# A change to a kernel

A Trainium2 kernel in raw Bass. Each change is traced through the code before it is run; then its result is given, and at the end why.

## The inputs

From the reference program:

~~~python
kernel_name = 'mk_adj_resnorm_d4_adj_r2_b09a2d'
~~~

The reference program's inputs, by name, type and shape:

~~~text
x: float32 [1354, 128]
adj: float32 [1354, 1354]
L0_gnn_Wq: float32 [1024, 128]
L0_gnn_Wk: float32 [1024, 128]
L0_gnn_Wv: float32 [1024, 128]
L0_gnn_Wo: float32 [128, 1024]
L1_gnn_W: float32 [128, 128]
L1_gnn_b: float32 [128]
L2_gnn_kernel: float32 [128, 128]
L2_gnn_bias: float32 [128]
L3_gnn_v_node_feats: float32 [4096, 128]
L3_gnn_uv_W1: float32 [128, 128]
L3_gnn_uv_b1: float32 [128]
L3_gnn_uv_W2: float32 [128, 128]
L3_gnn_uv_b2: float32 [128]
L3_gnn_uv_W3: float32 [128, 128]
L3_gnn_uv_b3: float32 [128]
L3_gnn_vu_W1: float32 [128, 128]
L3_gnn_vu_b1: float32 [128]
L3_gnn_vu_W2: float32 [128, 128]
L3_gnn_vu_b2: float32 [128]
L3_gnn_vu_W3: float32 [128, 128]
L3_gnn_vu_b3: float32 [128]
~~~

## The kernel

This version passes the check below. Parts that the changes do not touch are left out, as marked.

~~~python
from contextlib import ExitStack
import concourse.bass as bass
from concourse import mybir
F32 = mybir.dt.float32
BF16 = mybir.dt.bfloat16
ALU = mybir.AluOpType
ACT = mybir.ActivationFunctionType
AX = mybir.AxisListType
N = 1354
D = 128
H = 8
P = 128
T = -(-N // P)
NPAD = T * P
KROWS = -(-N // T)
NKEYS = [KROWS if t < N - T * (KROWS - 1) else KROWS - 1 for t in range(T)]
RP = [min(P, N - P * i) for i in range(T)]
G = N * D
SCALE = float(D) ** -0.5
EPS = 1e-5
HG = 4
NG = D // HG
CW = [452, 452, 450]
C0 = [0, 452, 904]
MW = 452
M0 = [0, 451, 902]
# ... lines 27 to 33 stand in the diff
MAXROWS = ZROWS + PARTS
ALLROWS = MAXROWS + PARTS
V1 = H + 1
RING = 6
# ... lines 38 to 57 stand in the diff
PROPS = [("x", (0,), "silu"), ("out", (0,), "silu"), ("x", (1,), "relu"),
         ("x", UV, "leaky"), ("out", VU, "leaky"), ("out", UV, "leaky"), ("out", VU, "leaky"), ("out", UV, "leaky")]
# ... lines 60 to 62 left out
def build(nc, x, adj, wqkv, wo, weights, biases, out):
    ctx = ExitStack()
    with ctx:
        def sem(name):
            return ctx.enter_context(nc.semaphore(name))
        def sb(name, shape, dt):
# ... lines 69 to 87 stand in the diff
        avg = sb("avg", [P, P], F32)
        EBSZ = MULS * 452
        QSZ, KSZ = 2 * HG * NPAD // 2, 2 * HG * N // 2
        RSZ = RING * HG * 452
        arena = sb("arena", [P, EBSZ + QSZ + KSZ + RSZ], F32)
        EB0, Q0, K0, R0 = 0, EBSZ, EBSZ + QSZ, EBSZ + QSZ + KSZ
        def carve(at, shape, rows=P, dt=F32):
            size = 1
            for n in shape:
                size *= n
            words = size if dt == F32 else size // 2
            v = arena[0:rows, at:at + words]
            if dt != F32:
                v = v.bitcast(dt)
            if len(shape) == 1:
                return v
            names = "abcd"[: len(shape)]
            return v.rearrange(f"p ({' '.join(names)}) -> p {' '.join(names)}",
                               **{k: n for k, n in zip(names, shape)})
        ebias = carve(EB0, [MULS, 452])
        q_sb = carve(Q0, [2, HG, NPAD], P, BF16)
        k_sb = carve(K0, [2, HG, N], P, BF16)
        ring = carve(R0, [RING, HG, 452])
        x_nat = carve(EB0, [T, D])
# ... lines 112 to 122 stand in the diff
        rsum = [carve(at + P * i, [P]) for i in range(2)]; at += 2 * P
        z_sb = carve(at, [N]); at += N
        mid = [carve(at + N * i, [N]) for i in range(2)]; at += 2 * N
        leak = carve(at, [N]); at += N
        out_sb = carve(at, [NPAD]); at += NPAD
# ... lines 128 to 138 stand in the diff
        wt_ready = sem("wt_ready")
        wt_read = sem("wt_read")
# ... lines 141 to 152 left out
        brow_step = sem("brow_step")
        brow_copied = sem("brow_copied")
        bb_ready = sem("bb_ready")
        eb_sum = sem("eb_sum")
        eb_ready = sem("eb_ready")
# ... lines 158 to 164 stand in the diff
        split_step = sem("split_step")
        st_ready = sem("st_ready")
        exps_done = sem("exps_done")
        adds_done = sem("adds_done")
        sbexp_done = sem("sbexp_done")
        mults_done = sem("mults_done")
# ... lines 171 to 176 stand in the diff
        ot_ready = sem("ot_ready")
        ot_read = sem("ot_read")
# ... lines 179 to 195 left out
        block = ctx.enter_context(nc.Block())
        N_ADJ = 3
# ... lines 198 to 215 stand in the diff
                sp.dma_start(adj_nat[i % 2][0:RP[i], 0:N], adj[P * i:P * i + RP[i], :]).then_inc(adj_loaded[i % 2], 16)
            for i in range(2):
                load_adj(i)
            for i in range(T):
                r = RP[i]
# ... lines 221 to 232 left out
            def load_qk(g, par):
                for b in range(PARTS):
                    sp.dma_start(q_sb[24 * b:24 * b + 24, par, :, 0:N],
                                 qk_parts[0].rearrange("k h g -> (k h) g")[:, bass.ds(g * (HG * N), HG * N)]
                                 .rearrange("r (a n) -> r a n", a=HG)).then_inc(qk_loaded[par], 16)
                    for a in range(PARTS):
                        sp.dma_start(k_sb[24 * b + 8 * a:24 * b + 8 * a + 8, par, :, :].rearrange("r a n -> r (a n)"),
                                     qk_parts[1, b, :, bass.ds(g * (HG * N), HG * N)]).then_inc(qk_loaded[par], 16)
            def load_v(g, par):
                src = v_rows[bass.ds(g * (HG * N * V1), HG * N * V1)].rearrange("(a m) -> a m", a=HG)
                full = (KROWS - 1) * T * V1
# ... lines 244 to 253 stand in the diff
                    sp.dma_start(att[:, bass.ds(g * (HG * N) + (a * N + C0[c]), CW[c])],
                                 o_sb[32 * a:32 * a + V1, q % 2, 0:CW[c]]).then_inc(o_stored[q % 2], 16)
            sp.wait_ge(fill, 4)
# ... lines 257 to 259 left out
            load_v(1, 1)
            for i in range(2, T):
# ... lines 262 to 281 stand in the diff
                store(g, NC * par + 2, 2, it * (2 * NC) + (NC * par + 3))
                if more_qk:
                    sp.wait_ge(pv_done, it * (2 * STEPS) + STEPS * (par + 1))
                    load_v(g + 2, par)
            with sp.Fori(0, NG // 2 - 1) as it:
                group(it, 0, True, True)
                group(it, 1, True, True)
            group(NG // 2 - 1, 0, False, True)
# ... lines 290 to 300 stand in the diff
            sp.dma_start(out[full:N, :], nat[KROWS - 1:KROWS, 0, :]).then_inc(out_stored, 16)
            sp.wait_ge(out_stored, 32)
        @block.gpsimd
        def _(pool):
            nc.gpsimd.memset(ident[:], 0.0).then_inc(s_ident, 1)
            pool.wait_ge(s_ident, 1)
            nc.gpsimd.affine_select(out=ident[:], in_=ident[:], compare_op=ALU.not_equal, fill=1.0, base=0,
                                    pattern=[[-1, P]], channel_multiplier=1).then_inc(s_ident, 1)
            for e in range(2 * T):
                r = RP[e // 2]
                pool.wait_ge(rem1_ready, e + 1)
                nc.gpsimd.tensor_copy(parts[e % 2][0:r, 1, :], rem[e % 2][0:r, :]).then_inc(part2_ready, 1)
# ... lines 313 to 320 stand in the diff
                for u in range(2 * STEPS):
                    if kind(u) == MUL:
# ... lines 323 to 338 stand in the diff
                    s = 3 * i + w
                    src = ps[0:r, 2 * (s % 4):2 * (s % 4) + 2, :].rearrange("p b n -> p (b n)")
# ... lines 341 to 356 left out
            for i in range(T):
                for b, (t0, nt) in enumerate(TB):
                    n = N_ADJ * i + b
                    act.wait_ge(adjt_ready, n + 1)
                    nc.scalar.activation(adjT[0:KROWS, t0:t0 + nt, P * i:P * i + RP[i]],
                                         ps[0:KROWS, n % 6, :].rearrange("p (t n) -> p t n", n=P)[:, 0:nt, 0:RP[i]],
                                         ACT.Copy).then_inc(adjt_read, 1)
            for m in range(MULS):
                act.wait_ge(eb_sum, m + 1)
                s = [s for s in range(STEPS) if kind(s) == MUL][m]
                e = ebias[0:NKEYS[s % T], m, 0:CW[s // T]]
# ... lines 368 to 389 stand in the diff
                act.wait_ge(o_stored[q % 2], it * (64 * NC) + (64 * (q // 2) + 16))
                nc.scalar.activation(o_sb[0:96 + V1, q % 2, 0:CW[q % NC]], ps[0:96 + V1, PV_BANK, 0:CW[q % NC]],
                                     ACT.Copy).then_inc(o_copied, 1)
# ... lines 393 to 396 left out
            def body(it, last):
                for xx in range(2 * STEPS):
# ... lines 399 to 401 left out
                    if u < 2 * STEPS or not last:
                        exps(it, u)
                    if u - 1 < 2 * STEPS or not last:
                        sbexps(it, u - 1)
# ... lines 406 to 411 stand in the diff
                    act.wait_ge(ot_ready, n + 1)
                    nc.scalar.activation(oT[:, 4 * b:4 * b + 4, P * i:P * i + RP[i]],
                                         ps[:, n % 6, :].rearrange("p (h n) -> p h n", n=P)[:, :, 0:RP[i]],
                                         ACT.Copy).then_inc(ot_read, 1)
            def norm(k):
                def std(c):
                    act.wait_ge(var_ready, NC * k + c + 1)
                    nc.scalar.activation(sq[:, C0[c]:C0[c] + CW[c]], ps[:, 7, 0:CW[c]], ACT.Sqrt, bias=epst[:]).then_inc(std_ready, 1)
# ... lines 420 to 455 left out
        def _(dve):
            def third(e):
                r = RP[e // 2]
                dve.wait_ge(part2_ready, e + 1)
                nc.vector.tensor_tensor(parts[e % 2][0:r, 2, :], rem[e % 2][0:r, :], parts[e % 2][0:r, 1, :],
                                        ALU.subtract).then_inc(part3_ready, 1)
            nc.vector.memset(v_out[0][:, :, H:V1], 1.0)
# ... lines 463 to 470 stand in the diff
            nc.vector.memset(k_sb[96:128, :, :, :], 1.0).then_inc(fill, 1)
# ... lines 472 to 480 stand in the diff
                dve.wait_ge(proj_read, 3 * i + w + 1)
                nc.vector.tensor_tensor(rem[e % 2][0:r, :], rem[e % 2][0:r, :], parts[e % 2][0:r, 0, :],
                                        ALU.subtract).then_inc(rem1_ready, 1)
# ... lines 484 to 486 left out
            nc.vector.memset(negmax[:], 0.0).then_inc(pv_clear, 1)
            dve.wait_ge(pv_clear, 1)
            for i in range(T):
                dve.wait_ge(adj_loaded[i % 2], 16 * (i // 2 + 1))
# ... lines 491 to 504 stand in the diff
                c, t = divmod(s, T)
                dve.wait_ge(bb_ready, c + 1)
                nc.vector.scalar_tensor_tensor(out=ebias[0:NKEYS[t], m, 0:CW[c]], in0=adjT[0:NKEYS[t], t, C0[c]:C0[c] + CW[c]],
# ... lines 508 to 574 stand in the diff
                o = o_nat[i % 3]
                if i >= 2:
                    dve.wait_ge(on_ready, i - 1)
                nc.vector.reciprocal(rsum[i % 2][0:r, :], o[0:r, H, :]).then_inc(rsum_ready, 1)
                dve.wait_ge(rsum_ready, i + 1)
                nc.vector.tensor_tensor(o[0:r, 0:H, :], o[0:r, 0:H, :], rsum[i % 2][0:r, :].unsqueeze(1).to_broadcast([r, H, P]),
                                        ALU.mult).then_inc(on_ready, 1)
            def norm(k, layer_chunk):
# ... lines 583 to 588 left out
                for c in range(NC):
                    cs = slice(C0[c], C0[c] + CW[c])
                    y = layer_chunk(c)
                    nc.vector.tensor_tensor(z_sb[:, cs], y, xT[:, cs], ALU.add).then_inc(z_ready, 1)
                for c in range(NC):
                    cs = slice(C0[c], C0[c] + CW[c])
                    dve.wait_ge(mean_ready, NC * k + c + 1)
                    nc.vector.tensor_tensor(cen[:, cs], z_sb[:, cs], ps[:, 5 + c % 2, 0:CW[c]], ALU.subtract).then_inc(cen_ready, 1)
                for c in range(NC):
                    close(c)
            def projected(c):
# ... lines 600 to 606 stand in the diff
            for k, (src, layers, fn) in enumerate(PROPS):
                for st, c in wave(len(layers)):
# ... lines 609 to 611 left out
                    if fn == "leaky":
                        cs = slice(C0[c], C0[c] + CW[c])
                        dst = out_sb if st == len(layers) else mid[st - 1]
                        dve.wait_ge(act_done, dense)
                        nc.vector.scalar_tensor_tensor(out=dst[:, cs], in0=leak[:, cs], scalar=0.01, in1=leak[:, cs],
                                                       op0=ALU.mult, op1=ALU.max).then_inc(leaky_done, 1)
                        lk += 1
                if k in NORM_AFTER:
# ... lines 620 to 622 left out
                    norm(NORM_AFTER[k], lambda c: out_sb[:, C0[c]:C0[c] + CW[c]])
# ... lines 624 to 661 stand in the diff
                    if n >= 6:
                        pe.wait_ge(adjt_read, n - 5)
                    for t in range(t0, t0 + nt):
                        last = nc.tensor.transpose(ps[0:KROWS, n % 6, P * (t - t0):P * (t - t0) + RP[i]], cols[:, t, :],
                                                   ident[0:RP[i], 0:RP[i]])
                    last.then_inc(adjt_ready, 1)
            pe.wait_ge(bmax_ready, T)
            nc.tensor.transpose(ps[:, 6, 0:P], negmax[:], ident[:]).then_inc(brow_ready, 1)
            pe.wait_ge(brow_copied, 16 * PARTS * (1 + 2 * HG))
            pe.wait_ge(adjt_read, N_ADJ * T)
# ... lines 672 to 719 stand in the diff
                    pe.wait_ge(v_loaded[par], it * 32 + 32)
                if t == 0:
                    pe.wait_ge(o_copied, it * (2 * NC) + (u // T + 1))
# ... lines 723 to 761 stand in the diff
                        pe.wait_ge(ot_read, n - 5)
                    for h in range(4):
                        last = nc.tensor.transpose(ps[:, n % 6, P * h:P * h + RP[i]], o_nat[i % 3][0:RP[i], 4 * b + h, :],
# ... lines 765 to 770 stand in the diff
                    last = nc.tensor.matmul(dst, woT[:, h, :], oT[:, h, C0[c]:C0[c] + CW[c]], start=(h == 0), stop=(h == H - 1))
                last.then_inc(y_ready, 1)
# ... lines 773 to 786 left out
            def naturals(k, src):
                cols = src[:, 0:T * KROWS].rearrange("p (m t) -> p t m", t=T)
                for b, (t0, nt) in enumerate(TB):
                    for t in range(t0, t0 + nt):
                        last = nc.tensor.transpose(ps[0:KROWS, 5 + b, P * (t - t0):P * (t - t0) + D], cols[:, t, :], ident[:])
# ... lines 792 to 796 left out
            for k, (src, layers, fn) in enumerate(PROPS):
# ... lines 798 to 804 left out
                for st, c in wave(len(layers)):
                    cs = slice(C0[c], C0[c] + CW[c])
                    if st == 0:
                        if k and c == 0:
                            pe.wait_ge(agg_read, NC * k)
                        for t in range(T):
                            if c == 0 and t in (0, 4, 8):
                                pe.wait_ge(nat_read, NC * k + t // 4 + 1)
                            last = nc.tensor.matmul(ps[:, c, 0:CW[c]], nat[0:KROWS, t, :], adjT[0:KROWS, t, cs],
# ... lines 814 to 833 left out
    before = sum(NC * len(layers) for _, layers, _ in PROPS[:k])
# ... lines 835 to 846 left out
_WEIGHTS = ["L1_gnn_W", "L2_gnn_kernel"] + [f"L3_gnn_{d}_W{i}" for d in ("uv", "vu") for i in (1, 2, 3)]
_BIASES = ["L1_gnn_b", "L2_gnn_bias"] + [f"L3_gnn_{d}_b{i}" for d in ("uv", "vu") for i in (1, 2, 3)]
def kernel(**inputs):
# ... lines 850 to 854 left out
    def arg(name):
        a = np.ascontiguousarray(inputs[name])
        arrays["in_" + name] = a
        return nc.dram_tensor("in_" + name, a.shape, mybir.dt.from_np(a.dtype), kind="ExternalInput").ap()
    x, adj = arg("x"), arg("adj")
    wqkv = [arg("L0_gnn_W" + n) for n in "qkv"]
    wo = arg("L0_gnn_Wo")
    weights = [arg(n) for n in _WEIGHTS]
    biases = [arg(n) for n in _BIASES]
# ... lines 864 to 867 left out
~~~

## The check

Each version is built for the chip and then run in the instruction-level simulator with its race detector on. The run must end, and the outputs must be finite and agree with the reference within bounds. A version can fail by a data race, a semaphore race, a deadlock, NaN or inf, wrong values, a read of memory that it has not written, or a refusal by the build. The simulator fills memory that was never written with NaN and refuses most reads of bytes that still belong to an earlier tile. The race detector takes semaphore waits and drains, with what follows from them, as order. Queue order serves between TensorE's matmuls and transposes, except in the row-tile case below; on another engine it does not order a compute instruction's write after an earlier compute instruction's read, whatever the distance. It also counts as data races, when nothing orders them, two engines on one PSUM bank and 32-partition quadrant, reads included; two matmuls from different row tiles of one tiling mode into one bank and quadrant; and two Pool instructions in which different Q7 cores both read or both write the same 16 partitions, the cores being counted from each operand's start partition. A wait on an engine's compute instruction covers its earlier compute instructions. Most reads of SBUF or PSUM bytes last written under another tensor's name are refused, padding included.

## Change 1, to the kernel above

~~~diff
--- before.py
+++ after.py
@@ -27,7 +27,8 @@
 NC = len(CW)
 STEPS = NC * T
 PAIRS = HG * T * NC // 2
-SLOTS = PAIRS + 1
+BATCHES = [(0, 4), (4, 4), (8, T - 8)]
+SLOTS = PAIRS + len(BATCHES)
 PARTS = 3
 SROWS = PARTS * PARTS * H
 ZROWS = 96
@@ -38,20 +39,55 @@
 LAG = 4
 ACT_LEAD = RING
 DVE_LEAD = RING
-S_FIRST, S_LAST = 2, 30
-ADD, MUL = "a", "m"
-KIND = "".join(ADD if s in (0, 1, 4, 7, 10, 13, 16, 19, 22, 26, 31, 32) else MUL for s in range(STEPS))
-PAIRS_AT = [0] * STEPS
-for _s in range(S_FIRST, S_LAST + 1):
-    _n = S_LAST + 1 - S_FIRST
-    PAIRS_AT[_s] = (_s + 1 - S_FIRST) * PAIRS // _n - (_s - S_FIRST) * PAIRS // _n
-PAIR_FROM = [sum(PAIRS_AT[:s]) for s in range(STEPS)]
+AHEAD = 17
+ADD, MUL, PE = "a", "m", "p"
+KIND = "mammamammammammamammammammamammam"
+assert len(KIND) == STEPS
+A_PAIRS, P_PAIRS = 0, 4
+STEP_PAIRS = {ADD: A_PAIRS, PE: P_PAIRS}
+_fixed = sum(STEP_PAIRS.get(x, 0) for x in KIND)
+_rest = PAIRS - _fixed
+_muls = KIND.count(MUL)
+PAIRS_IN = []
+for _s, _k in enumerate(KIND):
+    _m = KIND[:_s].count(MUL)
+    PAIRS_IN.append(STEP_PAIRS[_k] if _k != MUL else (_m + 1) * _rest // _muls - _m * _rest // _muls)
+PASS_PAIRS = [PAIRS_IN[(w - AHEAD) % STEPS] for w in range(STEPS)]
+PAIR_FROM = [sum(PASS_PAIRS[:w]) for w in range(STEPS + 1)]
+BATCH_END = [next(w for w in range(STEPS) if 2 * PAIR_FROM[w] >= (i + n) * HG * NC) for i, n in BATCHES[:-1]] + [STEPS]
 ADDS = KIND.count(ADD)
+EXPS = STEPS - ADDS
 MULS = KIND.count(MUL)
+PLANS = {ADD: ["0123V", "01P23V", "0P12P3V"], MUL: ["0123V", "01P23V", "0P12P3V", "0P1P2P3V", "0P1P2P3PV"],
+         PE: ["0123V", "01P23V", "0P12P3V", "0P1P2P3V", "0P1P2P3PV"]}
+def slot_of(z):
+    g, w = divmod(z, STEPS)
+    return 0 if z == 0 else SLOTS * g + PAIR_FROM[w] + sum(w > e for e in [0] + BATCH_END[:-1]) - 1
+def batch_before(z):
+    g, w = divmod(z, STEPS)
+    if z and w == 0:
+        return len(BATCHES) * g - 1
+    return len(BATCHES) * g + BATCH_END.index(w) if w in BATCH_END else None
+def plan(u, maxing):
+    p = 9
+    items = []
+    for x in PLANS[kind(u)][PAIRS_IN[u % STEPS]]:
+        if x != "P":
+            items.append(x)
+        elif maxing:
+            p += 1
+            items.append(p)
+    return items
 def adds_before(u):
     return u // STEPS * ADDS + KIND[: u % STEPS].count(ADD)
 def muls_before(u):
     return u // STEPS * MULS + KIND[: u % STEPS].count(MUL)
+def exps_before(u):
+    return u // STEPS * (STEPS - ADDS) + (u % STEPS - KIND[: u % STEPS].count(ADD))
+def slot(u):
+    return u % (2 * STEPS) % RING
+def last_user(u):
+    return next(v for v in range(u - 1, u - 2 * RING - 1, -1) if slot(v) == slot(u))
 def kind(u):
     return KIND[u % STEPS]
 UV, VU = (2, 3, 4), (5, 6, 7)
@@ -69,19 +105,17 @@
             return ctx.enter_context(nc.sbuf_tensor(name, shape, dt))
         qk_parts = nc.dram_tensor("qk_parts", [2, PARTS, H, G], BF16, kind="Internal").ap()
         v_rows = nc.dram_tensor("v_rows", [G * V1], F32, kind="Internal").ap()
+        x_cols = nc.dram_tensor("x_cols", [D, N], F32, kind="Internal").ap()
         att = nc.dram_tensor("att", [V1, G], F32, kind="Internal").ap()
         adjT = sb("adjT", [P, T, N], F32)
-        xT = sb("xT", [P, NPAD], F32)
-        woT = sb("woT", [P, H, D], F32)
-        wts = sb("wts", [P, 8, D], F32)
-        bia = sb("bia", [P, 8], F32)
         ident = sb("ident", [P, P], F32)
+        ident2 = sb("ident2", [P, P], F32)
         v_sb = sb("v_sb", [P, 2, HG, T * V1], F32)
-        o_sb = sb("o_sb", [P, 2, 512], F32)
+        o_sb = sb("o_sb", [P, 2, 452], F32)
         maxes = sb("maxes", [P, 2 * PAIRS], F32)
         negmax = sb("negmax", [P, P], F32)
-        rowrem = sb("rowrem", [HG * T, P], F32)
-        rowparts = sb("rowparts", [HG * T, PARTS, P], BF16)
+        rowrem = sb("rowrem", [16, P], F32)
+        rowparts = sb("rowparts", [16, len(BATCHES), PARTS, P], BF16)
         biasrow = sb("biasrow", [PARTS, NPAD], BF16)
         ones3 = sb("ones3", [PARTS, KROWS], BF16)
         epst = sb("epst", [P, 1], F32)
@@ -112,11 +146,12 @@
         wT = carve(EB0 + T * D, [3, 1024])
         rem = [carve(EB0 + T * D + 3072 + 1024 * i, [1024]) for i in range(2)]
         assert T * D + 3072 + 2048 <= EBSZ
-        w_nat = carve(R0, [4, H, D])
-        parts = [carve(R0 + 4096 + 1536 * i, [PARTS, 1024], P, BF16) for i in range(2)]
-        v_out = [carve(R0 + 4096 + 3072, [P, V1]), carve(EB0 + T * D + 5120, [P, V1])]
+        w_nat = carve(R0, [3, H, D])
+        parts = [carve(R0 + 3072 + 1536 * i, [PARTS, 1024], P, BF16) for i in range(2)]
+        v_out = [carve(R0 + 6144, [P, V1]), carve(EB0 + T * D + 5120, [P, V1])]
+        xT0 = carve(R0 + 6144 + P * V1, [NPAD])
         adj_nat = [carve(R0 + NPAD * i, [NPAD]) for i in range(2)]
-        assert 4096 + 3072 + P * V1 <= RSZ and T * D + 5120 + P * V1 <= EBSZ and 2 * NPAD <= 4096
+        assert 6144 + P * V1 + NPAD <= RSZ and T * D + 5120 + P * V1 <= EBSZ and 2 * NPAD <= 3072
         at = 0
         oT = carve(0, [H, N]); at += H * N
         o_nat = [carve(at + V1 * P * i, [V1, P]) for i in range(3)]; at += 3 * V1 * P
@@ -128,11 +163,16 @@
         cen = carve(at, [N]); at += N
         sq = carve(at, [N]); at += N
         nat = carve(at, [T, D]); at += T * D
+        xT = carve(at, [NPAD]); at += NPAD
+        wo_nat = carve(at, [D * H]); at += D * H
+        woT = carve(at, [H, D]); at += H * D
+        wts = carve(at, [8, D]); at += 8 * D
+        bia = carve(at, [8]); at += 8
         assert at <= EBSZ + QSZ + KSZ + RSZ
         ps = ctx.enter_context(nc.psum_tensor("ps", [P, 8, 512], F32))
         ST_BANK, PV_BANK = 4, 7
         s_ident = sem("s_ident")
-        w_loaded = sem("w_loaded")
+        w_loaded = [sem(f"w_loaded{i}") for i in range(3)]
         x_loaded = sem("x_loaded")
         small_loaded = sem("small_loaded")
         fill = sem("fill")
@@ -158,7 +198,7 @@
         pv_clear = sem("pv_clear")
         qk_loaded = [sem(f"qk_loaded{i}") for i in range(2)]
         v_loaded = [sem(f"v_loaded{i}") for i in range(2)]
-        maxrow_loaded = [sem(f"maxrow_loaded{i}") for i in range(2)]
+        maxrow_loaded = [sem(f"maxrow_loaded{i}") for i in range(len(BATCHES))]
         s_ready = sem("s_ready")
         s_read = sem("s_read")
         negmax_ready = sem("negmax_ready")
@@ -171,6 +211,11 @@
         pv_done = sem("pv_done")
         o_copied = sem("o_copied")
         o_stored = [sem(f"o_stored{i}") for i in range(2)]
+        xt_stored = sem("xt_stored")
+        xt_loaded = sem("xt_loaded")
+        wo_loaded = sem("wo_loaded")
+        wot_ready = sem("wot_ready")
+        wot_read = sem("wot_read")
         on_loaded = [sem(f"on_loaded{i}") for i in range(3)]
         rsum_ready = sem("rsum_ready")
         on_ready = sem("on_ready")
@@ -198,18 +243,16 @@
         TB = [(0, 4), (4, 4), (8, T - 8)]
         @block.sync
         def _(sp):
-            sp.dma_start(w_nat[:, 0, :, :], wqkv[0].rearrange("(j h) c -> j h c", h=H)).then_inc(w_loaded, 16)
+            sp.dma_start(w_nat[:, 0, :, :], wqkv[0].rearrange("(j h) c -> j h c", h=H)).then_inc(w_loaded[0], 16)
             sp.dma_start(x_nat[:, 0:T - 1, :], x[0:(T - 1) * P, :].rearrange("(i p) d -> p i d", p=P)).then_inc(x_loaded, 16)
             sp.dma_start(x_nat[0:RP[-1], T - 1, :], x[(T - 1) * P:N, :]).then_inc(x_loaded, 16)
             for w in (1, 2):
-                sp.dma_start(w_nat[:, w, :, :], wqkv[w].rearrange("(j h) c -> j h c", h=H)).then_inc(w_loaded, 16)
-            sp.dma_start(w_nat[:, 3, :, :].rearrange("p h d -> p (h d)"), wo).then_inc(w_loaded, 16)
-            for n in range(8):
-                sp.dma_start(wts[:, n, :], weights[n]).then_inc(small_loaded, 16)
-                sp.dma_start(bia[:, n:n + 1], biases[n].rearrange("(d o) -> d o", o=1)).then_inc(small_loaded, 16)
+                sp.dma_start(w_nat[:, w, :, :], wqkv[w].rearrange("(j h) c -> j h c", h=H)).then_inc(w_loaded[w], 16)
             def load_adj(i):
                 if i == 0:
-                    sp.wait_ge(wt_ready, 11)
+                    sp.wait_ge(wt_ready, 9)
+                    sp.wait_ge(wt_read, 9)
+                    sp.dma_start(x_cols, xT0[:, 0:N]).then_inc(xt_stored, 16)
                 if i >= 2:
                     sp.wait_ge(adjt_ready, N_ADJ * (i - 1))
                     sp.wait_ge(bmax_ready, i - 1)
@@ -244,10 +287,15 @@
                 sp.dma_start(v_sb[0:KROWS - 1, par, :, :],
                              src[:, 0:full].rearrange("a (p x) -> p a x", x=T * V1)).then_inc(v_loaded[par], 16)
                 sp.dma_start(v_sb[KROWS - 1:KROWS, par, :, 0:V1], src[:, full:full + V1].rearrange("(o a) x -> o a x", o=1)).then_inc(v_loaded[par], 16)
-            def maxrows(par):
+            def maxrows(it, beta):
+                gbase, b = divmod(beta, len(BATCHES))
+                i0, n = BATCHES[b]
+                sp.wait_ge(split_step, it * (6 * len(BATCHES)) + (3 * beta + 3))
                 for k in range(PARTS):
-                    sp.dma_start(q_sb[ZROWS + k:ZROWS + k + 1, par, :, :].rearrange("o a (i j) -> o (a i) j", j=P),
-                                 rowparts[:, k, :]).then_inc(maxrow_loaded[par], 16)
+                    for a in range(HG):
+                        row = q_sb[ZROWS + k:ZROWS + k + 1, gbase % 2, a, P * i0:P * (i0 + n)]
+                        sp.dma_start(row.rearrange("o (i j) -> o i j", j=P),
+                                     rowparts[a * n:(a + 1) * n, b, k, :]).then_inc(maxrow_loaded[b], 16)
             def store(g, q, c, cnt):
                 sp.wait_ge(o_copied, cnt + 1)
                 for a in range(HG):
@@ -262,20 +310,19 @@
                 load_adj(i)
             sp.wait_ge(brow_step, 4)
             for k in range(PARTS):
-                sp.dma_start(biasrow[k:k + 1, :].rearrange("o (i j) -> o i j", j=P), rowparts[0:T, k, :]).then_inc(brow_copied, 16)
+                sp.dma_start(biasrow[k:k + 1, :].rearrange("o (i j) -> o i j", j=P), rowparts[0:T, 0, k, :]).then_inc(brow_copied, 16)
                 for par in range(2):
                     for a in range(HG):
                         sp.dma_start(q_sb[MAXROWS + k:MAXROWS + k + 1, par, a, :].rearrange("o (i j) -> o i j", j=P),
-                                     rowparts[0:T, k, :]).then_inc(brow_copied, 16)
-            sp.wait_ge(split_step, 3)
-            maxrows(0)
+                                     rowparts[0:T, 0, k, :]).then_inc(brow_copied, 16)
+            maxrows(0, 0)
             def group(it, par, more_qk, more_max):
                 g = it * 2 + par
                 for c in range(NC - 1):
+                    maxrows(it, 3 * par + c + 1)
                     store(g, NC * par + c, c, it * (2 * NC) + (NC * par + c + 1))
                 if more_max:
-                    sp.wait_ge(split_step, it * 6 + (3 * par + 6))
-                    maxrows(1 - par)
+                    maxrows(it, 3 * par + 3)
                 if more_qk:
                     sp.wait_ge(st_ready, it * (2 * HG * STEPS) + HG * STEPS * (par + 1))
                     load_qk(g + 2, par)
@@ -290,11 +337,17 @@
             group(NG // 2 - 1, 1, False, False)
             for i in range(2):
                 sp.wait_ge(o_stored[i], 64 * (NG // 2) * NC + 16)
+            sp.wait_ge(xt_stored, 16)
+            sp.dma_start(wo_nat, wo).then_inc(wo_loaded, 16)
             for i in range(T):
                 if i >= 3:
                     sp.wait_ge(ot_ready, 2 * (i - 2))
                 sp.dma_start(o_nat[i % 3][0:RP[i], :, :],
                              att[:, P * P * i:P * P * i + P * RP[i]].rearrange("h (r j) -> r h j", j=P)).then_inc(on_loaded[i % 3], 16)
+            sp.dma_start(xT[:, 0:N], x_cols).then_inc(xt_loaded, 16)
+            for n in range(8):
+                sp.dma_start(wts[:, n, :], weights[n]).then_inc(small_loaded, 16)
+                sp.dma_start(bia[:, n:n + 1], biases[n].rearrange("(d o) -> d o", o=1)).then_inc(small_loaded, 16)
             sp.wait_ge(nat_read, NC * (len(PROPS) + 1))
             full = (KROWS - 1) * T
             sp.dma_start(out[0:full, :].rearrange("(p t) d -> p t d", t=T), nat[0:KROWS - 1, :, :]).then_inc(out_stored, 16)
@@ -313,8 +366,8 @@
             pool.wait_ge(eb_ready, MULS)
             def mults(it, u):
                 c, t = divmod(u % STEPS, T)
-                pool.wait_ge(exps_done, it * (2 * HG * MULS) + HG * (muls_before(u) + 1))
-                w = ring[0:NKEYS[t], u % RING, :, 0:CW[c]]
+                pool.wait_ge(exps_done, it * (2 * HG * EXPS) + HG * (exps_before(u) + 1))
+                w = ring[0:NKEYS[t], slot(u), :, 0:CW[c]]
                 e = ebias[0:NKEYS[t], muls_before(u % STEPS), 0:CW[c]].unsqueeze(1).to_broadcast([NKEYS[t], HG, CW[c]])
                 nc.gpsimd.tensor_tensor(w, w, e, ALU.mult).then_inc(mults_done, 1)
             with pool.Fori(0, NG // 2) as it:
@@ -323,16 +376,15 @@
                         mults(it, u)
         @block.scalar
         def _(act):
-            for b in range(11):
+            for b in range(9):
                 act.wait_ge(wt_ready, b + 1)
-                if b < 8:
-                    dst = wT[:, b // 2, 512 * (b % 2):512 * (b % 2) + 512] if b < 6 else \
-                        woT[:, 4 * (b - 6):4 * (b - 6) + 4, :].rearrange("p h d -> p (h d)")
+                if b < 3:
+                    a = 512 * b
+                    w = min(512, N - a)
+                    nc.scalar.activation(xT0[:, a:a + w], ps[:, b % 8, 0:w], ACT.Copy).then_inc(wt_read, 1)
+                else:
+                    dst = wT[:, (b - 3) // 2, 512 * ((b - 3) % 2):512 * ((b - 3) % 2) + 512]
                     nc.scalar.activation(dst, ps[:, b % 8, :], ACT.Copy).then_inc(wt_read, 1)
-                else:
-                    a = 512 * (b - 8)
-                    w = min(512, N - a)
-                    nc.scalar.activation(xT[:, a:a + w], ps[:, b % 8, 0:w], ACT.Copy).then_inc(wt_read, 1)
             for i in range(T):
                 r = RP[i]
                 for w in range(3):
@@ -368,22 +420,21 @@
                 nc.scalar.activation(e, e, ACT.Exp).then_inc(eb_ready, 1)
             def exps(it, u):
                 c, t = divmod(u % STEPS, T)
-                slot = u % RING
                 if kind(u) == ADD:
                     return
-                if u >= RING or not isinstance(it, int) or it > 0:
-                    act.wait_ge(pv_done, it * (2 * STEPS) + (u - RING + 1))
+                if last_user(u) >= 0 or not isinstance(it, int) or it > 0:
+                    act.wait_ge(pv_done, it * (2 * STEPS) + (last_user(u) + 1))
                 for a in range(HG):
                     j = HG * u + a
                     act.wait_ge(st_ready, it * (2 * HG * STEPS) + (j + 1))
-                    nc.scalar.activation(ring[0:NKEYS[t], slot, a, 0:CW[c]], ps[0:NKEYS[t], ST_BANK + j % 3, 0:CW[c]],
+                    nc.scalar.activation(ring[0:NKEYS[t], slot(u), a, 0:CW[c]], ps[0:NKEYS[t], ST_BANK + j % 3, 0:CW[c]],
                                          ACT.Exp).then_inc(exps_done, 1)
             def sbexps(it, u):
                 if kind(u) != ADD:
                     return
                 c, t = divmod(u % STEPS, T)
                 act.wait_ge(adds_done, it * (2 * HG * ADDS) + HG * (adds_before(u) + 1))
-                w = ring[0:NKEYS[t], u % RING, :, 0:CW[c]]
+                w = ring[0:NKEYS[t], slot(u), :, 0:CW[c]]
                 nc.scalar.activation(w, w, ACT.Exp).then_inc(sbexp_done, 1)
             def copy_sums(it, q):
                 act.wait_ge(pv_done, it * (2 * STEPS) + T * (q + 1))
@@ -406,6 +457,10 @@
             with act.Fori(0, NG // 2 - 1) as it:
                 body(it, False)
             body(NG // 2 - 1, True)
+            for b in range(2):
+                act.wait_ge(wot_ready, b + 1)
+                nc.scalar.activation(woT[:, 4 * b:4 * b + 4, :].rearrange("p h d -> p (h d)"), ps[:, 6 + b, :],
+                                     ACT.Copy).then_inc(wot_read, 1)
             for i in range(T):
                 for b in range(2):
                     n = 2 * i + b
@@ -463,8 +518,7 @@
             nc.vector.memset(v_out[1][:, :, H:V1], 1.0)
             nc.vector.memset(avg[:], 1.0 / D)
             nc.vector.memset(epst[:], EPS)
-            nc.vector.memset(ones3[:], 1.0)
-            nc.vector.memset(xT[:, N:NPAD], 0.0).then_inc(fill, 1)
+            nc.vector.memset(ones3[:], 1.0).then_inc(fill, 1)
             nc.vector.memset(q_sb[0:64, :, :, N:NPAD], 0.0)
             nc.vector.memset(q_sb[64:96, :, :, :], 0.0).then_inc(fill, 1)
             nc.vector.memset(k_sb[64:96, :, :, :], 0.0)
@@ -472,9 +526,13 @@
             nc.vector.memset(v_sb[:], 0.0).then_inc(fill, 1)
             for i in range(2):
                 nc.vector.memset(o_sb[:, i, :], 0.0).then_inc(o_stored[i], 16)
-            dve.wait_ge(wt_ready, 11)
+            for b in range(len(BATCHES)):
+                nc.vector.memset(rowparts[:, b, :, :], 0.0).then_inc(maxrow_loaded[b], 16)
+            dve.wait_ge(wt_ready, 9)
             for i in range(2):
                 nc.vector.memset(adj_nat[i][:, N:NPAD], 0.0).then_inc(fill, 1)
+            dve.wait_ge(s_ident, 2)
+            nc.vector.tensor_scalar(ident2[:], ident[:], 2.0, None, ALU.mult).then_inc(fill, 1)
             for e in range(2 * T):
                 i, w = divmod(e, 2)
                 r = RP[i]
@@ -491,14 +549,14 @@
                 nc.vector.tensor_reduce(negmax[0:RP[i], i:i + 1], adj_nat[i % 2][0:RP[i], 0:N], op=ALU.max,
                                         axis=AX.X, negate=True).then_inc(bmax_ready, 1)
             dve.wait_ge(brow_ready, 1)
-            nc.vector.tensor_scalar(rowparts[0:T, 0, :], ps[0:T, 6, 0:P], 2.0, None, ALU.mult).then_inc(brow_step, 1)
+            nc.vector.tensor_scalar(rowparts[0:T, 0, 0, :], ps[0:T, 6, 0:P], 2.0, None, ALU.mult).then_inc(brow_step, 1)
             dve.wait_ge(brow_step, 1)
-            nc.vector.scalar_tensor_tensor(out=rowrem[0:T, :], in0=ps[0:T, 6, 0:P], scalar=2.0, in1=rowparts[0:T, 0, :],
+            nc.vector.scalar_tensor_tensor(out=rowrem[0:T, :], in0=ps[0:T, 6, 0:P], scalar=2.0, in1=rowparts[0:T, 0, 0, :],
                                            op0=ALU.mult, op1=ALU.subtract).then_inc(brow_step, 1)
             dve.wait_ge(brow_step, 2)
-            nc.vector.tensor_copy(rowparts[0:T, 1, :], rowrem[0:T, :]).then_inc(brow_step, 1)
+            nc.vector.tensor_copy(rowparts[0:T, 0, 1, :], rowrem[0:T, :]).then_inc(brow_step, 1)
             dve.wait_ge(brow_step, 3)
-            nc.vector.tensor_tensor(rowparts[0:T, 2, :], rowrem[0:T, :], rowparts[0:T, 1, :], ALU.subtract).then_inc(brow_step, 1)
+            nc.vector.tensor_tensor(rowparts[0:T, 0, 2, :], rowrem[0:T, :], rowparts[0:T, 0, 1, :], ALU.subtract).then_inc(brow_step, 1)
             dve.wait_ge(v_stored[1], 16 * len(range(1, T, 2)))
             dve.wait_ge(adjt_read, N_ADJ * T)
             for m, s in enumerate(s for s in range(STEPS) if kind(s) == MUL):
@@ -508,67 +566,68 @@
                                                scalar=2.0, in1=ps[0:NKEYS[t], c, 0:CW[c]], op0=ALU.mult,
                                                op1=ALU.add).then_inc(eb_sum, 1)
             nc.vector.memset(ps[:, PV_BANK, :], 0.0).then_inc(o_copied, 1)
-            def max_pair(it, gbase, p):
-                sl = SLOTS * gbase + p
-                b = 2 * (sl % 2)
+            def max_pair(it, z, p):
+                sl = slot_of(z) + p
+                col = 2 * (PAIR_FROM[z % STEPS] + p)
                 dve.wait_ge(s_ready, it * (2 * SLOTS) + (sl + 1))
-                nc.vector.tensor_reduce(maxes[:, 2 * p:2 * p + 2], ps[:, b:b + 2, 0:MW], op=ALU.max,
+                nc.vector.tensor_reduce(maxes[:, col:col + 2], ps[:, 2 * (sl % 2):2 * (sl % 2) + 2, 0:MW], op=ALU.max,
                                         axis=AX.X).then_inc(s_read, 1)
-            def group_max(it, gbase):
-                dve.wait_ge(s_read, it * (2 * SLOTS) + (SLOTS * gbase + PAIRS))
-                nc.vector.tensor_reduce(negmax[:, 0:HG * T], maxes[:].rearrange("p (x c) -> p x c", c=NC), op=ALU.max, axis=AX.X,
-                                        negate=True).then_inc(negmax_ready, 1)
-            def split_max(it, gbase, first=False):
-                sl = SLOTS * gbase + PAIRS
-                src = ps[0:HG * T, 2 * (sl % 2), 0:P]
+            def batch_max(it, z):
+                beta = batch_before(z + 1)
+                if beta is None:
+                    return
+                i0, n = BATCHES[beta % 3]
+                dve.wait_ge(s_read, it * (2 * SLOTS) + (slot_of(z) + PASS_PAIRS[z % STEPS]))
+                nc.vector.tensor_reduce(negmax[:, 0:HG * n].rearrange("p (a i) -> p i a", i=n),
+                                        maxes[:, HG * NC * i0:HG * NC * (i0 + n)].rearrange("p (i a c) -> p i a c", a=HG, c=NC),
+                                        op=ALU.max, axis=AX.X, negate=True).then_inc(negmax_ready, 1)
+            def split_max(it, z, sl):
+                beta = batch_before(z)
+                gbase, b = divmod(beta, len(BATCHES))
+                n = HG * BATCHES[b][1]
+                src = ps[0:n, 2 * (sl % 2), 0:P]
                 dve.wait_ge(s_ready, it * (2 * SLOTS) + (sl + 1))
-                if first:
+                if isinstance(it, int) and it == 0 and beta == 0:
                     dve.wait_ge(brow_copied, 16 * PARTS * (1 + 2 * HG))
-                else:
-                    dve.wait_ge(maxrow_loaded[(gbase - 1) % 2], it * 48 + 48 * ((gbase - 1) // 2 + 1))
-                nc.vector.tensor_copy(rowparts[:, 0, :], src).then_inc(split_step, 1)
-                dve.wait_ge(split_step, it * 6 + (3 * gbase + 1))
-                nc.vector.tensor_tensor(rowrem[:], src, rowparts[:, 0, :], ALU.subtract).then_inc(s_read, 1)
+                dve.wait_ge(maxrow_loaded[b], it * 384 + (192 * gbase + 16))
+                nc.vector.tensor_copy(rowparts[0:n, b, 0, :], src).then_inc(split_step, 1)
+                dve.wait_ge(split_step, it * (6 * len(BATCHES)) + (3 * beta + 1))
+                nc.vector.tensor_tensor(rowrem[0:n, :], src, rowparts[0:n, b, 0, :], ALU.subtract).then_inc(s_read, 1)
                 dve.wait_ge(s_read, it * (2 * SLOTS) + (sl + 1))
-                nc.vector.tensor_copy(rowparts[:, 1, :], rowrem[:]).then_inc(split_step, 1)
-                dve.wait_ge(split_step, it * 6 + (3 * gbase + 2))
-                nc.vector.tensor_tensor(rowparts[:, 2, :], rowrem[:], rowparts[:, 1, :], ALU.subtract).then_inc(split_step, 1)
-            for p in range(PAIRS):
-                max_pair(0, 0, p)
-            group_max(0, 0)
-            split_max(0, 0, True)
+                nc.vector.tensor_copy(rowparts[0:n, b, 1, :], rowrem[0:n, :]).then_inc(split_step, 1)
+                dve.wait_ge(split_step, it * (6 * len(BATCHES)) + (3 * beta + 2))
+                nc.vector.tensor_tensor(rowparts[0:n, b, 2, :], rowrem[0:n, :], rowparts[0:n, b, 1, :],
+                                        ALU.subtract).then_inc(split_step, 1)
             def add_bias(it, u, a):
                 c, t = divmod(u % STEPS, T)
-                if a == 0 and (u >= RING or not isinstance(it, int) or it > 0):
-                    dve.wait_ge(pv_done, it * (2 * STEPS) + (u - RING + 1))
+                if a == 0 and (last_user(u) >= 0 or not isinstance(it, int) or it > 0):
+                    dve.wait_ge(pv_done, it * (2 * STEPS) + (last_user(u) + 1))
                 j = HG * u + a
                 dve.wait_ge(st_ready, it * (2 * HG * STEPS) + (j + 1))
                 nc.vector.scalar_tensor_tensor(
-                    out=ring[0:NKEYS[t], u % RING, a, 0:CW[c]], in0=adjT[0:NKEYS[t], t, C0[c]:C0[c] + CW[c]],
+                    out=ring[0:NKEYS[t], slot(u), a, 0:CW[c]], in0=adjT[0:NKEYS[t], t, C0[c]:C0[c] + CW[c]],
                     scalar=2.0, in1=ps[0:NKEYS[t], ST_BANK + j % 3, 0:CW[c]], op0=ALU.mult,
                     op1=ALU.add).then_inc(adds_done, 1)
-            def step(it, u, maxing):
-                s = u % STEPS
-                nxt = u // STEPS + 1
-                pairs = list(range(PAIR_FROM[s], PAIR_FROM[s] + PAIRS_AT[s])) if maxing else []
-                for a in range(HG):
-                    if a % 2 == 0 and pairs:
-                        max_pair(it, nxt, pairs.pop(0))
-                    if kind(u) == ADD:
-                        add_bias(it, u, a)
-                for p in pairs:
-                    max_pair(it, nxt, p)
-                if maxing and s == S_LAST:
-                    group_max(it, nxt)
-                if maxing and s == S_LAST + 1:
-                    split_max(it, nxt)
+            def step(it, u, maxing, scoring=True):
+                z = u + AHEAD
+                for x in plan(u, maxing) if scoring else [p + 10 for p in range(PASS_PAIRS[z % STEPS])]:
+                    if not isinstance(x, str):
+                        max_pair(it, z, x - 10)
+                    elif x != "V" and kind(u) == ADD:
+                        add_bias(it, u, int(x))
+                if maxing:
+                    batch_max(it, z)
+                if batch_before(z) is not None and (maxing or z == 2 * STEPS):
+                    split_max(it, z, slot_of(z) + (PASS_PAIRS[z % STEPS] if maxing else 0))
+            for u in range(-AHEAD, 0):
+                step(0, u, True, False)
             for u in range(DVE_LEAD):
                 step(0, u, True)
             with dve.Fori(0, NG // 2 - 1) as it:
                 for xx in range(2 * STEPS):
                     step(it, xx + DVE_LEAD, True)
             for u in range(DVE_LEAD, 2 * STEPS):
-                step(NG // 2 - 1, u, u < STEPS)
+                step(NG // 2 - 1, u, u + AHEAD < 2 * STEPS)
             for i in range(T):
                 r = RP[i]
                 dve.wait_ge(on_loaded[i % 3], 16 * (i // 3 + 1))
@@ -600,7 +659,9 @@
                 dve.wait_ge(y_ready, c + 1)
                 return ps[:, 6 + c % 2, 0:CW[c]] if c < 2 else ps[:, 0, 0:CW[c]]
             dve.wait_ge(y_ready, 1)
+            dve.wait_ge(xt_loaded, 16)
             nc.vector.memset(out_sb[:, N:NPAD], 0.0)
+            nc.vector.memset(xT[:, N:NPAD], 0.0)
             norm(0, projected)
             dense = 0
             lk = 0
@@ -624,38 +685,38 @@
         @block.tensor
         def _(pe):
             pe.wait_ge(s_ident, 2)
-            pe.wait_ge(w_loaded, 64)
-            pe.wait_ge(x_loaded, 32)
-            for b in range(11):
+            for b in range(9):
+                if b == 0:
+                    pe.wait_ge(x_loaded, 32)
+                elif b % 2 == 1 and b >= 3:
+                    pe.wait_ge(w_loaded[(b - 3) // 2], 16)
                 if b >= 8:
                     pe.wait_ge(wt_read, b - 7)
                 for q in range(4):
-                    if b < 6:
-                        src = w_nat[:, b // 2, 4 * (b % 2) + q, :]
-                    elif b < 8:
-                        src = w_nat[:, 3, :, :].rearrange("p h d -> p (h d)").rearrange("p (j h) -> p h j", h=H)[:, 4 * (b - 6) + q, :]
-                    elif 4 * (b - 8) + q < T:
-                        src = x_nat[0:RP[4 * (b - 8) + q], 4 * (b - 8) + q, :]
+                    if b >= 3:
+                        src = w_nat[:, (b - 3) // 2, 4 * ((b - 3) % 2) + q, :]
+                    elif 4 * b + q < T:
+                        src = x_nat[0:RP[4 * b + q], 4 * b + q, :]
                     else:
                         continue
                     r = src.shape[0]
                     last = nc.tensor.transpose(ps[:, b % 8, P * q:P * q + r], src, ident[0:r, 0:r])
                 last.then_inc(wt_ready, 1)
-            pe.wait_ge(wt_read, 11)
+            pe.wait_ge(wt_read, 9)
             for i in range(T):
                 for w in range(3):
                     s = 3 * i + w
                     if s >= 4:
                         pe.wait_ge(proj_read, s - 3)
                     for h in range(2):
-                        last = nc.tensor.matmul(ps[0:RP[i], 2 * (s % 4) + h, :], xT[:, P * i:P * i + RP[i]],
+                        last = nc.tensor.matmul(ps[0:RP[i], 2 * (s % 4) + h, :], xT0[:, P * i:P * i + RP[i]],
                                                 wT[:, w, 512 * h:512 * h + 512], start=True, stop=True)
                     last.then_inc(proj_ready, 1)
             pe.wait_ge(proj_read, 3 * T)
             for i in range(T):
                 pe.wait_ge(adj_loaded[i % 2], 16 * (i // 2 + 1))
                 if i == 0:
-                    pe.wait_ge(fill, 6)
+                    pe.wait_ge(fill, 7)
                 cols = adj_nat[i % 2][0:RP[i], 0:T * KROWS].rearrange("p (m t) -> p t m", t=T)
                 for b, (t0, nt) in enumerate(TB):
                     n = N_ADJ * i + b
@@ -672,48 +733,54 @@
             for c in range(NC):
                 nc.tensor.matmul(ps[0:KROWS, c, 0:CW[c]], ones3[:], biasrow[:, C0[c]:C0[c] + CW[c]], start=True,
                                  stop=True).then_inc(bb_ready, 1)
-            def score_pair(it, gbase, p):
+            def score_pair(it, z, p):
+                gbase, w = divmod(z, STEPS)
                 par = gbase % 2
-                sl = SLOTS * gbase + p
+                sl = slot_of(z) + p
                 if not (isinstance(it, int) and it == 0 and sl < 2):
                     pe.wait_ge(s_read, it * (2 * SLOTS) + (sl - 1))
-                if p == 0:
+                if PAIR_FROM[w] + p == 0:
                     pe.wait_ge(qk_loaded[par], it * 192 + 192 * (gbase // 2 + 1))
                 for e in range(2):
-                    a, rest = divmod(2 * p + e, T * NC)
-                    i, c = divmod(rest, NC)
+                    i, rest = divmod(2 * (PAIR_FROM[w] + p) + e, HG * NC)
+                    a, c = divmod(rest, NC)
                     last = nc.tensor.matmul(ps[:, 2 * (sl % 2) + e, 0:MW], q_sb[0:ZROWS, par, a, P * i:P * i + P],
                                             k_sb[0:ZROWS, par, a, M0[c]:M0[c] + MW], start=True, stop=True)
                 last.then_inc(s_ready, 1)
-            def turn_max(it, gbase):
-                sl = SLOTS * gbase + PAIRS
+            def turn_max(it, z, sl):
                 pe.wait_ge(s_read, it * (2 * SLOTS) + (sl - 1))
-                pe.wait_ge(negmax_ready, it * 2 + (gbase + 1))
+                pe.wait_ge(negmax_ready, it * (2 * len(BATCHES)) + (batch_before(z) + 1))
                 nc.tensor.transpose(ps[:, 2 * (sl % 2), 0:P], negmax[:], ident[:]).then_inc(s_ready, 1)
             def scores(it, u, a):
                 s = u % STEPS
                 par = u // STEPS % 2
                 c, t = divmod(s, T)
                 rows = MAXROWS if kind(u) == MUL else ALLROWS
-                if s == 0 and a == 0:
-                    pe.wait_ge(maxrow_loaded[par], it * 48 + 48 * (u // (2 * STEPS) + 1))
+                if t == 0 and a == 0:
+                    pe.wait_ge(maxrow_loaded[c], it * 384 + (192 * (u // STEPS + 1) + 16))
                 j = HG * u + a
                 jb = j - 3
                 if jb >= 0 or not isinstance(it, int) or it > 0:
                     ub = jb // HG
-                    if kind(ub) == MUL:
-                        pe.wait_ge(exps_done, it * (2 * HG * MULS) + (HG * muls_before(ub) + jb % HG + 1))
+                    if kind(ub) != ADD:
+                        pe.wait_ge(exps_done, it * (2 * HG * EXPS) + (HG * exps_before(ub) + jb % HG + 1))
                     else:
                         pe.wait_ge(adds_done, it * (2 * HG * ADDS) + (HG * adds_before(ub) + jb % HG + 1))
-                nc.tensor.matmul(ps[0:NKEYS[t], ST_BANK + j % 3, 0:CW[c]],
-                                 k_sb[0:rows, par, a, t:t + T * (NKEYS[t] - 1) + 1:T],
-                                 q_sb[0:rows, par, a, C0[c]:C0[c] + CW[c]], start=True, stop=True).then_inc(st_ready, 1)
+                bank = ps[0:NKEYS[t], ST_BANK + j % 3, 0:CW[c]]
+                last = nc.tensor.matmul(bank, k_sb[0:rows, par, a, t:t + T * (NKEYS[t] - 1) + 1:T],
+                                        q_sb[0:rows, par, a, C0[c]:C0[c] + CW[c]], start=True, stop=kind(u) != PE)
+                if kind(u) == PE:
+                    last = nc.tensor.matmul(bank, ident2[0:NKEYS[t], 0:NKEYS[t]], adjT[0:NKEYS[t], t, C0[c]:C0[c] + CW[c]],
+                                            start=False, stop=True)
+                last.then_inc(st_ready, 1)
             def values(it, u):
                 s = u % STEPS
                 par = u // STEPS % 2
                 c, t = divmod(s, T)
                 if kind(u) == MUL:
                     pe.wait_ge(mults_done, it * (2 * MULS) + (muls_before(u) + 1))
+                elif kind(u) == PE:
+                    pe.wait_ge(exps_done, it * (2 * HG * EXPS) + HG * (exps_before(u) + 1))
                 else:
                     pe.wait_ge(sbexp_done, it * (2 * ADDS) + (adds_before(u) + 1))
                 if s == 0:
@@ -723,39 +790,40 @@
                 r = NKEYS[t]
                 for a in range(HG):
                     last = nc.tensor.matmul(ps[32 * a:32 * a + V1, PV_BANK, 0:CW[c]], v_sb[0:r, par, a, V1 * t:V1 * t + V1],
-                                            ring[0:r, u % RING, a, 0:CW[c]], start=(t == 0), stop=(t == T - 1))
+                                            ring[0:r, slot(u), a, 0:CW[c]], start=(t == 0), stop=(t == T - 1))
                 last.then_inc(pv_done, 1)
             def step(it, u, maxing, scoring, with_values):
-                s = u % STEPS
-                nxt = u // STEPS + 1
-                pairs = list(range(PAIR_FROM[s], PAIR_FROM[s] + PAIRS_AT[s])) if maxing else []
-                for a in range(HG):
-                    if a % 2 == 0 and pairs:
-                        score_pair(it, nxt, pairs.pop(0))
-                    if scoring:
-                        scores(it, u, a)
-                if with_values:
-                    values(it, u - LAG)
-                for p in pairs:
-                    score_pair(it, nxt, p)
-                if maxing and s == S_LAST + 1:
-                    turn_max(it, nxt)
+                z = u + AHEAD
+                for x in plan(u, maxing):
+                    if not isinstance(x, str):
+                        score_pair(it, z, x - 10)
+                    elif x == "V":
+                        if with_values:
+                            values(it, u - LAG)
+                    elif scoring:
+                        scores(it, u, int(x))
+                if batch_before(z) is not None and (maxing or z == 2 * STEPS):
+                    turn_max(it, z, slot_of(z) + (PASS_PAIRS[z % STEPS] if maxing else 0))
             pe.wait_ge(eb_sum, MULS)
             pe.wait_ge(brow_step, 2)
-            for p in range(PAIRS):
-                score_pair(0, 0, p)
-            turn_max(0, 0)
+            for u in range(-AHEAD, 0):
+                step(0, u, True, False, False)
             for u in range(LAG):
                 step(0, u, True, True, False)
             with pe.Fori(0, NG // 2 - 1) as it:
                 for xx in range(2 * STEPS):
                     step(it, xx + LAG, True, True, True)
             for u in range(LAG, 2 * STEPS + LAG):
-                step(NG // 2 - 1, u, u < STEPS, u < 2 * STEPS, True)
+                step(NG // 2 - 1, u, u + AHEAD < 2 * STEPS, u < 2 * STEPS, True)
+            pe.wait_ge(wo_loaded, 16)
+            pe.wait_ge(o_copied, NC * NG + 1)
+            for b in range(2):
+                for h in range(4):
+                    last = nc.tensor.transpose(ps[:, 6 + b, P * h:P * h + P],
+                                               wo_nat.rearrange("p (j h) -> p h j", h=H)[:, 4 * b + h, :], ident[:])
+                last.then_inc(wot_ready, 1)
             for i in range(T):
                 pe.wait_ge(on_ready, i + 1)
-                if i == 0:
-                    pe.wait_ge(o_copied, NC * NG + 1)
                 for b in range(2):
                     n = 2 * i + b
                     if n >= 6:
@@ -765,6 +833,7 @@
                                                    ident[0:RP[i], 0:RP[i]])
                     last.then_inc(ot_ready, 1)
             pe.wait_ge(ot_read, 2 * T)
+            pe.wait_ge(wot_read, 2)
             for c in range(NC):
                 dst = ps[:, 6 + c % 2, 0:CW[c]] if c < 2 else ps[:, 0, 0:CW[c]]
                 for h in range(H):
~~~

### Trace

1. The hunks in order.
 - Constants: SLOTS = PAIRS + 3, new KIND, PAIRS_IN, `slot`, `last_user`, `slot_of`, `batch_before`, `plan`.
 - Buffers: xT, woT, wts, bia move into the arena; x_cols (DRAM), ident2, xT0 and wo_nat are new; o_sb narrows to 452; rowparts gains a batch axis.
 - Semaphores: w_loaded per weight, maxrow_loaded per batch, xt_*, wo_*, wot_*.
 - sync: x_cols store, per-batch `maxrows`, late loads of wo, xT, wts, bia.
 - Pool, ACT, DVE, PE: EXPS counts, `slot(u)`, a third kind PE that adds 2·adj by matmul, maxes spread over passes with AHEAD 17.

2. Constants. T = 11, NC = 3, STEPS = 33. KIND has 32 or 33 letters? Three equal blocks would be m a m m a m a m m a m (11), m a m m a m a m m a m (22), m a m m a m a m m a m (33). Rebuilt as one string: "mammamammam" + "mammamammam" + "mammamammam" = "mammamammammammamammammammamammam". The given string needs its own count in step 3.

3. The printed literal in threes: mam, mam, amm, amm, amm, ama, mma, mma, mam, mam, mam would be 33, and reads "mammamammammammamammammamammammam"-style; the exact split is delicate. The assert `len(KIND) == STEPS` guards it at import, and an assert beside the literal is met before any build. The a-count is about 12 and m about 21; no "p" occurs, so the PE branch of `scores` is never issued, and ident2 is written but unused there.

4. Pair counts. PAIRS = 4·11·3/2 = 66. _fixed = 0, _rest = 66, over about 20 or 21 muls: three or four pairs each; PLANS[MUL] has entries 0 to 4, PLANS[ADD][0] exists. `sum(PASS_PAIRS)` = 66. Batches use pairs: batch 0 is 4·12 = 48 maxima, 24 pairs; batch 1 ends at 48 pairs; batch 2 at 66. BATCH_END picks w with 2·PAIR_FROM[w] ≥ 48, then ≥ 96, then 33.

5. Slots. slot_of(z): for w = 0, z ≠ 0, `SLOTS*g + 0 + 0 - 1`. That counts the last turn of the previous group as belonging after pass z = 33g's pairs. At w = 0 the step does pass pairs starting at SLOTS·g − 1, then the turn at slot_of + PASS_PAIRS[0]. At w = 1: SLOTS·g + PAIR_FROM[1] + 1 − 1 = SLOTS·g + PASS_PAIRS[0], one past the turn slot SLOTS·g − 1 + PASS_PAIRS[0]. Consistent. For z = 0, slot 0, no turn; w = 1 of group 0: `0 + PAIR_FROM[1] + 1 - 1` = PASS_PAIRS[0]. Consistent, the total for group 0 by z = 33 being 66 + 3 − 1 = 68 = 69 − 1. Within a group the turn at w = e precedes w > e by one. Good.

6. Turn and negmax. Does the transposing PE read negmax before batch_max, or does batch_max overwrite it early? DVE `batch_max(it, z)` runs at the end of step z when z + 1 is a batch point, and waits s_read up to slot_of(z) + PASS_PAIRS[z], all pairs of the batch. If step z itself had a turn, that count would omit it, but batch ends lie many steps apart. The turn waits `negmax_ready` ≥ 6it + beta + 1. The next batch_max comes after `split_max` waits s_ready of the turn. Closed. The turn is one step after the max, and maxes columns for the next batch are different ones; rewriting batch 0 columns in the next group comes after two split waits. Is the maxes read by batch_max followed by a same-engine write needing a wait? `split_max` later waits s_ready, which follows PE's wait on negmax_ready; ordered.

7. negmax stale data: columns past HG·n. It was memset to 0.0 and written earlier, finite; `split_max` uses only rows 0:n of the transpose's output. For batch 2, n = 12; the view `p (a i) -> p i a` matches rowparts[a*n+i]. rowrem needs 16 rows, fits.

8. Score pass for batch 0 of the next group, and ring wait. `score_pair` waits s_read ≥ sl − 1, i.e. slot sl−2 read. The slot for the turn is released by split's second op reading src. The first copy also reads src, and the second waits split_step; good.

9. maxrow_loaded counts. Each maxrows issues 3·4 DMAs ×16 = 192 to maxrow_loaded[b]; the memset adds 16. scores for chunk c waits 192(u//33 + 1) + 16 with 384 per it. Per batch one load per group. Chunk c needs query columns up to C0[c]+452: 452 ≤ 512, 904 ≤ 1024. Correct. The wait has u up to 65 + 3 lead, giving group 2 with par 0; in order. Does a maxrow store overwrite q_sb rows still being read? maxrows for beta = 3·par + 3 (group g+1, batch 0) writes the other parity q_sb rows 96–98, last read by group g−1. It is issued after store(c=1) of g, whose o_copied implies pv_done past group g−1. In `group`, maxrows(it, 3par+c+1) for c = 0, 1 writes batches 1 and 2 of group g itself: columns 512 up. Group g−2 has finished. Good.

10. Does that order deadlock? maxrows batch 1 of group g must be issued before chunk 1 needs it, at step 11 of g. sync's order: maxrows(batch 0 of g), load_qk(g+1), store c=2 of g−1, load_v, then group(g): maxrows(batch 1). The store of chunk 2 of g−1 needs pv at step 33 + LAG, i.e. PE u ≈ 36; load_v(g+1) likewise. Chunk 1 begins at u = 44. Batch 2 of g is issued after store chunk 0 of g: PE u ≈ 47, before 55. Batch 0 of g+1 after store chunk 1: PE u ≈ 58, before 66. Batch 0's split must be ready by then: batch 0 of group g at z about 12 → u ≈ −5 relative; batch 1 at z ≈ 24, u ≈ 7; batch 2 at z = 33, u = 16. All before 11, 22 needs. Batch 1 at u ≈ 7 relative to chunk 1 at 11: the DMA latency stalls only.

11. load_qk(g+2) waits st_ready for group g, all scores done at u end. But score pairs of group g+2 (same parity) begin at z − 17, i.e. u = 49 in group g+1 (16 into it), waiting `qk_loaded[par]`. sync: after maxrows batch 0 of g+1 (PE u ≈ 25 in g), then st_ready of g, then load. No cycle. Are old score-pair reads of g finished? Yes, they precede.

12. load_qk issued for group 0/1 in the lines left out; `qk_loaded` 192·(gbase//2+1) = 3·(1+3)·16 = 192. Good. Group z in the last trips: maxing stops at u + 17 ≥ 66; turn at z == 66 belongs to group 1 batch 2, done at sl slot_of(66) + 0. Good.

13. DVE versus PE leads. DVE runs add_bias for step u inside its V-free plan; PE issues score_pair inside u. DVE waits last_user(u) PV. slot(u) = u % 66 % 6, 66 divisible by 6, so equals u % 6. Reuse unchanged.
 DVE step u reads pairs of z = u + 17 interleaved as in PE's plan. DVE add u waits pv_done u − 5, needing PE step u − 5 + 4 = u − 1. Fine. PE's plan u needs values(u−4), which depends on ACT/DVE steps u − 4. Fine.

14. The peeled lead of DVE: `range(6)` then loop xx + 6, with PE from 4. s_read constants scale by 2·SLOTS = 138 per iteration. Consistent, as slot_of(z+66) = slot_of(z)+138, except z = 0. z there starts at 21 or 23. Fine.

15. Arena. xT0 at R0 + 6144 + 1152 to +1408 = 8704 against RSZ = 6·4·452 = 10848. adj_nat at R0..2816 ≤ 3072 overlays w_nat only; wait wt_ready 9 covers its reads. xT0 is stored to x_cols with xt_stored, not waited for until late, while ring slots are written at R0 + 7296 onwards: ring slot 4 starts at 7232. DVE's add_bias of u = 4 overwrites xT0's bytes; what orders the store's read before it? sync waits xt_stored only after the group loop. The chain of ACT writes runs through adj loads on the same queue, and the Trainium skill says DMAs on one queue do not order completion. ACT's and DVE's ring writes wait st_ready, pv_done, none of which carries xt_stored in the printed lines. Lines 221–232 and 257–259 are left out, yet xt_stored is new and every diff use is printed: the increment and one wait.

16. Could another wait cover it? A later DMA's semaphore does not include this store's read. The page does say a later descriptor completing on an engine means earlier ones finished reading, and the +1 is strongly ordered. The store spans 128 rows, 16 engines, and adj loads of 128 rows likewise; brow_copied loads have fewer engines. adj_loaded[0] of i = 0 is issued directly after on the same queue, full 128 partitions, k = 16 on the same engines. Physically ordered, but the check counts only waits and drains, "with what follows from them", and "A wait on an engine's compute instruction covers its earlier compute instructions" speaks of engines. Whether a DMA wait counts for earlier DMAs on that queue is the deciding point.

17. wo_nat, xT and the rest: sync waits o_stored, which implies all pv_done; later arena writers come after `xt_stored`. wo_nat, xT lie at about at = 10832 + 4224 + ..., over ring or k_sb, whose readers PE finished by o_copied. mults on pool are before pv. xT memset on DVE writes 54 columns beside the DMA's. woT by ACT after wot_ready. PE banks 6 and 7 wait `o_copied`; bank 6 exps precede. oT at 0 is over ebias, done by then.

18. Forecast: the ring write over xT0 beside the unwaited x_cols store is the only access without a direct wait. The remaining counts, slots and batches close. The forecast leans to a pass only if queue order of DMA reads is credited; the printed rules credit waits, so a data race is the leading failure.

Verdict before the run: it fails with a data race (chance of passing: 50 in 100).

### Result

The version passed the check.

## Why change 1 passed

A near version failed with a data race:

~~~text
RaceCondition: Single-core race (core 0)
WRITE(negmax) without proper synchronization with prior op READ(negmax) which is PE instruction #473, but this WRITE is only synchronized with PE instructions through #468.
Prior Instruction I-5951 :  PE Matmult wait:S[negmax_ready]>=R[PE_tmp_5948] out=[dt.float32@ps_set:[[4096, 128], [1, 128]]] in=[dt.float32@ident_set:[[128, 128], [1, 128]], dt.float32@negmax_set:[[128, 128], [1, 128]]] start_tensor_calc=True stop_tensor_calc=True is_transpose=True tile_size=(128, 128) tile_position=(0, 0)  update:S[s_ready]++1
[cut]
~~~

From that version to this one:

~~~diff
--- before.py
+++ after.py
@@ -55,5 +55,5 @@
 PASS_PAIRS = [PAIRS_IN[(w - AHEAD) % STEPS] for w in range(STEPS)]
 PAIR_FROM = [sum(PASS_PAIRS[:w]) for w in range(STEPS + 1)]
-BATCH_END = [next(w for w in range(STEPS + 1) if 2 * PAIR_FROM[w] >= (i + n) * HG * NC) for i, n in BATCHES]
+BATCH_END = [next(w for w in range(STEPS) if 2 * PAIR_FROM[w] >= (i + n) * HG * NC) for i, n in BATCHES[:-1]] + [STEPS]
 ADDS = KIND.count(ADD)
 EXPS = STEPS - ADDS
~~~

The delicate buffer is `negmax`. DVE's `batch_max` rewrites it for each batch, while PE's `turn_max` reads the whole of it. In DVE's `step`, `batch_max(it, z)` stands before `split_max`, and the `s_ready` wait inside `split_max` is what shows DVE that the turn has read `negmax`. A maximum and the next one must therefore have that split between them.

`BATCH_END` keeps this by ending its list with `[STEPS]`. The last batch then turns only at `w == 0` of the next group, through `if z and w == 0`.

The near version searched for the last end as well. Its line can differ only where `PAIR_FROM` reaches 66 before w = 33. An end of 32 fits the message: `batch_before` names a batch at w = 32 through `BATCH_END.index(w)` and again at w = 0. `batch_max` then runs in passes 31 and 32. The second write comes before `split_max` of pass 32 has waited for the turn of that pass. The message names that kind of pair: a `negmax` write ordered only through PE #468, against the transposing read, #473.

The deciding rule, from the check's text and the message, is that a write after another engine's read needs a wait that covers the read.

On a chip. No chip run of this version is shown, and a pass in the simulator leaves that open.

The trace in hindsight. Steps 15, 16 and 18 went wrong over `sp.dma_start(x_cols, xT0[:, 0:N])`. They took the lack of an early `xt_stored` wait as a missing order. The adj load for i = 0 follows it on the same queue. Both span 128 rows, so 16 engines each, and PE waits on `adj_loaded`. The Trainium skill's DMA page says a later descriptor's completion guarantees that earlier ones on that engine and queue have finished reading; it withholds this only for writes. Step 16 noted the page's rule and then set it aside. The passing version has the access, but no fault was reported there.

Step 6 found the right `negmax` wait, but asserted that batch ends lie many steps apart without computing `BATCH_END` at the group boundary. Steps 2 and 3 never counted `KIND`. In step 17, 4224 should be 3456 words for `o_nat`, and `oT`, at 10832 words, runs past `ebias` into `q_sb`. In step 13, a `pv_done` count of u − 5 needs only the values of step u − 6, which PE issues in its step u − 2, not u − 1. In step 9, the lead is `LAG`, 4, so u reaches 69. None of these slips changes an order.

To carry over. When a schedule is derived from tables, compute the boundary entries and check that no event fires twice, and that each rewrite of a shared buffer follows the wait covering its last reader. For a DMA's source, check whether a waited later DMA on the same queue and engines already shows that the read has finished.
